# A change to a kernel

A Trainium2 kernel in raw Bass. Each change is traced through the code before it is run; then its result is given, and at the end why.

## The inputs

From the reference program:

~~~python
kernel_name = 'mk_adj_preln_d1_adj_r2_99bdff'
_drawn_inputs = setup_inputs
def setup_inputs(seed: int=0):
    np.random.seed(seed)
    _w = jnp.asarray
    def _rec_inputs():
        import jax
        import jax.numpy as jnp
        _gk = jax.random.key(seed)
        x = 7.22e-05 + 1 * jax.random.normal(jax.random.fold_in(_gk, 1), (16, 512, 512), jnp.float32)
        _a = jax.random.bernoulli(jax.random.fold_in(_gk, 2), 0.00390625, (16, 512, 512))
        _a = jnp.logical_or(_a, jnp.swapaxes(_a, -1, -2))
        _a = jnp.logical_or(_a, jnp.eye(512, dtype=bool))
        adj = _a.astype(jnp.int32)
        return (x, adj)
    x, adj = _rec_inputs()
    def _L0_gnn_setup():
        import jax, jax.numpy as jnp
        import numpy as np
        import math
        D_MODEL = 512
        N_HEADS = 16
        D_HEAD = D_MODEL // N_HEADS
        B, S = (4, 1024)
        key = jax.random.key(seed)
        ks = jax.random.split(key, 10)
        x = jax.random.normal(ks[0], (B, S, D_MODEL), dtype=jnp.float32)
        mask = jax.random.randint(ks[1], (B, S, S), 0, 2, dtype=jnp.int32)
        eye = jnp.eye(S, dtype=jnp.int32)[None]
        mask = jnp.maximum(mask, eye)
        std = 1.0 / math.sqrt(D_MODEL)
        Wq = jax.random.normal(ks[2], (D_MODEL, D_MODEL), dtype=jnp.float32) * std
        Wk = jax.random.normal(ks[3], (D_MODEL, D_MODEL), dtype=jnp.float32) * std
        Wv = jax.random.normal(ks[4], (D_MODEL, D_MODEL), dtype=jnp.float32) * std
        Wo = jax.random.normal(ks[5], (D_MODEL, D_MODEL), dtype=jnp.float32) * std
        bq = jnp.zeros((D_MODEL,), dtype=jnp.float32)
        bk = jnp.zeros((D_MODEL,), dtype=jnp.float32)
        bv = jnp.zeros((D_MODEL,), dtype=jnp.float32)
        bo = jnp.zeros((D_MODEL,), dtype=jnp.float32)
        return {'x': x, 'mask': mask, 'Wq': Wq, 'bq': bq, 'Wk': Wk, 'bk': bk, 'Wv': Wv, 'bv': bv, 'Wo': Wo, 'bo': bo}
    _L0_gnn_all = _L0_gnn_setup()
    _L0_gnn_in = {k: v for k, v in _L0_gnn_all.items() if k in ('Wq', 'bq', 'Wk', 'bk', 'Wv', 'bv', 'Wo', 'bo')}
    del _L0_gnn_all
    return {'x': x, 'adj': adj, 'L0_gnn_Wq': _L0_gnn_in['Wq'], 'L0_gnn_bq': _L0_gnn_in['bq'], 'L0_gnn_Wk': _L0_gnn_in['Wk'], 'L0_gnn_bk': _L0_gnn_in['bk'], 'L0_gnn_Wv': _L0_gnn_in['Wv'], 'L0_gnn_bv': _L0_gnn_in['bv'], 'L0_gnn_Wo': _L0_gnn_in['Wo'], 'L0_gnn_bo': _L0_gnn_in['bo']}
def setup_inputs(seed=0):
    import zlib
    import numpy as np
    out = dict(_drawn_inputs(seed))
    spreads = {'L0_gnn_bq': (0.0, 0.645),
     'L0_gnn_bk': (0.0, 0.8),
     'L0_gnn_bv': (0.0, 0.1),
     'L0_gnn_bo': (0.0, 0.1)}
    factors = {}
    for name, (base, spread) in spreads.items():
        noise = np.random.default_rng([zlib.crc32(name.encode()), seed]).standard_normal(out[name].shape)
        drawn = base * np.exp(spread * noise) if base else spread * noise
        out[name] = jnp.asarray(drawn.astype(out[name].dtype))
    for name, factor in factors.items():
        out[name] = (out[name] * factor).astype(out[name].dtype)
    return out
~~~

## The kernel

This version passes the check below. Parts that the changes do not touch are left out, as marked.

~~~python
from contextlib import ExitStack
import concourse.bass as bass
from concourse import mybir
ALU = mybir.AluOpType
ACT = mybir.ActivationFunctionType
F32 = mybir.dt.float32
F32R = mybir.dt.float32r
BF16 = mybir.dt.bfloat16
I32 = mybir.dt.int32
P = 128
HEADS = 16
# ... lines 12 to 33 stand in the diff
    SCALE = float(DH) ** -0.5
    assert S == NT * P and D == NT * P and DH * GROUP == P
    LOOP_FROM, LOOP_TO = 2, B - 2
    assert (LOOP_TO - LOOP_FROM) % 2 == 0
    x_rows = x.rearrange("b (t p) d -> (b t) p d", p=P)
    adj_rows = adj.rearrange("b (t p) d -> (b t) p d", p=P)
    out_rows = out.rearrange("b (t p) d -> (b t) p d", p=P)
    with ExitStack() as ctx:
        def sb(name, shape, dt):
            return ctx.enter_context(nc.sbuf_tensor(name, shape, dt))
        def sem(name):
            return ctx.enter_context(nc.semaphore(name))
        w_hi = {n: sb(f"w{n}_hi", [P, NT, D], F32R) for n in "qkvo"}
        w_lo = {n: sb(f"w{n}_lo", [P, NT, D], F32R) for n in "qkvo"}
        hT_hi = sb("hT_hi", [P, NT, S], F32R)
        hT_lo = sb("hT_lo", [P, NT, S], F32R)
        q_stack = sb("q_stack", [STACK + 2, NT, GROUP, S], F32R)
        k_stack = sb("k_stack", [STACK + 2, NT, GROUP, S], F32R)
        v_sb = sb("v_sb", [P, 2, NT, D], F32)
# ... lines 53 to 68 stand in the diff
        minus_half = sb("minus_half", [P, 1], F32)
        stats = sb("stats", [P, 6], F32)
        mean_var = sb("mean_var", [P, 2, 2], F32)
        var_eps = sb("var_eps", [P, 2, 1], F32)
        rstd = sb("rstd", [P, 2, 1], F32)
        neg_max = sb("neg_max", [P, 2, 16], F32)
        exp_sum = sb("exp_sum", [P, 2, 16], F32)
        ln_sum = sb("ln_sum", [P, 16], F32)
# ... lines 77 to 93 stand in the diff
        c_in = sem("c_in")
        stats_done, aggr_done = sem("stats_done"), sem("aggr_done")
        var_done, rstd_done, norm_done = sem("var_done"), sem("rstd_done"), sem("norm_done")
        h_turned, h_hi_done, h_lo_done = sem("h_turned"), sem("h_hi_done"), sem("h_lo_done")
        bias_done = sem("bias_done")
        m_turned, m_done = sem("m_turned"), sem("m_done")
        qkv_done, out_done = sem("qkv_done"), sem("out_done")
        qk_hi_done, qk_lo_done = sem("qk_hi_done"), sem("qk_lo_done")
        v_done = sem("v_done")
        scores1, masked_max, exp1_done = sem("scores1"), sem("masked_max"), sem("exp1_done")
# ... lines 104 to 109 stand in the diff
            return isinstance(b, int)
        def have(b):
            return not known(b) or 0 <= b < B
        def due(count):
            return max(count, 0) if known(count) else count
        class Counter:
            def __init__(self, eng, name, step=1):
                self.eng, self.reg, self.step = eng, eng.alloc_register(name), step
            def start(self, value):
                self.eng.reg_mov(self.reg, value)
            def advance(self):
# ... lines 121 to 126 stand in the diff
            for k in range(first, LOOP_FROM):
                block(k, k % 2)
            for counter, value in counters:
                counter.start(value)
            with eng.Fori(LOOP_FROM, LOOP_TO, 2) as k:
                block(k, 0)
                block(k + 1, 1)
            for k in range(LOOP_TO, B + 2):
                block(k, k % 2)
        block = ctx.enter_context(nc.Block())
        @block.sync
        def _(sp):
            next_part = Counter(sp, "next_part")
            def load_x(b, t):
                if have(b):
                    row = 4 * b + t
                    sp.wait_ge(h_turned, due(4 * b + t - 1))
                    sp.dma_start(x_tile[:, t % 2, :], x_rows[bass.ds(row, 1)].rearrange("a p d -> (a p) d")
                                 ).then_inc(x_in[t % 2], 16)
# ... lines 146 to 154 stand in the diff
                    sp.wait_ge(y_out[t % 2], due(16 * (2 * b + t // 2)))
                    sp.dma_start(y_tile[:, t % 2, :], x_rows[bass.ds(row, 1)].rearrange("a p d -> (a p) d")
                                 ).then_inc(y_in[t % 2], 16)
            def store_y(b, t):
                if have(b):
                    row = 4 * b + t
                    sp.wait_ge(y_done, due(4 * b + t + 1))
                    sp.dma_start(out_rows[bass.ds(row, 1)].rearrange("a p d -> (a p) d"), y_tile[:, t % 2, :]
                                 ).then_inc(y_out[t % 2], 16)
            def load_stack(b, i):
                if not have(b):
                    return
                kind, g = QK_ORDER[i]
                stack = q_stack if kind == "q" else k_stack
# ... lines 169 to 197 stand in the diff
                    if u % 4 == 1:
# ... lines 199 to 207 stand in the diff
                if n in "vo":
# ... lines 209 to 218 stand in the diff
                sp.wait_ge(s, 16 * 2 * B)
# ... lines 220 to 226 stand in the diff
            nc.gpsimd.affine_select(out=ident[:], in_=ident[:], compare_op=ALU.not_equal, fill=1.0, base=0,
                                    pattern=[[-1, P]], channel_multiplier=1).then_inc(ident_done, 1)
            pool.wait_ge(ident_done, 3)
            nc.gpsimd.tensor_copy(ident_b[:], ident[:]).then_inc(ident_done, 1)
            pool.wait_ge(small_in, 64)
            def form_rstd(b, t):
                if have(b):
                    pool.wait_ge(aggr_done, due(4 * b + t + 1) if known(b) else next_aggr.reg)
                    if not known(b):
                        next_aggr.advance()
                    nc.gpsimd.tensor_scalar(var_eps[:, t % 2, :], mean_var[:, t % 2, 1:2], LN_EPS, None, ALU.add
                                            ).then_inc(var_done, 1)
                    pool.wait_ge(var_done, due(4 * b + t + 1))
                    nc.gpsimd.tensor_tensor(rstd[:, t % 2, :], var_eps[:, t % 2, :], minus_half[:], ALU.pow
# ... lines 241 to 252 stand in the diff
                    pool.wait_ge(y_in[t % 2], due(16 * (2 * b + t // 2 + 1)))
                    nc.gpsimd.tensor_tensor(y_tile[:, t % 2, :], y_tile[:, t % 2, :], bo_row[:], ALU.add
                                            ).then_inc(y_plus_bo, 1)
            def step(k, parity):
# ... lines 257 to 260 left out
                for t in range(NT):
                    form_bias(k, t)
                for t in range(2):
# ... lines 264 to 276 stand in the diff
                act.wait_ge(w_in[w], 16)
                nc.scalar.activation(w_hi[w][:], probs[:, 4 * (n % 2):4 * (n % 2) + 4, :], ACT.Identity).then_inc(w_hi_done, 1)
            act.wait_ge(w_lo_done, 4)
# ... lines 280 to 285 stand in the diff
                            act.wait_ge(pv_done, due(16 * b + n // 4 - 1))
# ... lines 287 to 334 stand in the diff
                    dve.wait_ge(aggr_done, due(4 * b + t))
                    nc.vector.bn_stats(stats[:], x_tile[:, t % 2, :]).then_inc(stats_done, 1)
                    dve.wait_ge(norm_done, due(4 * b + t - 1))
                    dve.wait_ge(stats_done, due(4 * b + t + 1) if known(b) else next_stats.reg)
                    if not known(b):
                        next_stats.advance()
                    nc.vector.bn_aggr(mean_var[:, t % 2, :], stats[:]).then_inc(aggr_done, 1)
            def normalise(b, t):
                if have(b):
                    dve.wait_ge(rstd_done, due(4 * b + t + 1))
                    nc.vector.tensor_scalar(x_tile[:, t % 2, :], x_tile[:, t % 2, :], mean_var[:, t % 2, 0:1],
                                            rstd[:, t % 2, :], ALU.subtract, ALU.mult).then_inc(norm_done, 1)
            def form_c(b, g):
                dve.wait_ge(ln_done, due(4 * b + g + 1))
                nc.vector.tensor_tensor(c_all[:], neg_max[:, g % 2, :], ln_sum[:], ALU.subtract).then_inc(c_sum_done, 1)
                dve.wait_ge(c_sum_done, due(4 * b + g + 1))
                dve.wait_ge(c_turned, due(4 * b + g))
                nc.vector.tensor_scalar(c_parts[:, 0, :], c_all[:], 1.0 / SCALE, None, ALU.mult).then_inc(c_hi_done, 1)
                dve.wait_ge(c_hi_done, due(4 * b + g + 1))
                nc.vector.scalar_tensor_tensor(out=c_parts[:, 1, :], in0=c_all[:], scalar=1.0 / SCALE,
                                               in1=c_parts[:, 0, :].bitcast(F32), op0=ALU.mult, op1=ALU.subtract
                                               ).then_inc(c_lo_done, 1)
            def take_turn(k, kind, n, rel):
                b = k + rel
                if not have(b):
                    return
# ... lines 361 to 383 stand in the diff
                        col = 4 * j + qt
                        if g == 0 and j == 0:
                            dve.wait_ge(bias_done, due(4 * b + qt + 1))
# ... lines 387 to 407 stand in the diff
                                                    ).then_inc(y_done, 1)
# ... lines 409 to 426 stand in the diff
                    if u == 56: normalise(k + 1, 0)
                    if u == 58: normalise(k + 1, 1)
            for n in range(4):
                w = "qkvo"[n]
                dve.wait_ge(w_hi_done, n + 1)
                nc.vector.tensor_tensor(w_lo[w][:], probs[:, 4 * (n % 2):4 * (n % 2) + 4, :], w_hi[w][:].bitcast(F32),
                                        ALU.subtract).then_inc(w_lo_done, 1)
            dve.wait_ge(small_in, 64)
# ... lines 435 to 437 left out
        def _(pe):
            def wait_tile_out(k, T):
# ... lines 440 to 444 left out
                elif kind == "v":
                    pe.wait_ge(v_done, due(4 * k + n + 1))
                else:
# ... lines 448 to 464 stand in the diff
                return nc.tensor.matmul(acc, w_l, m_h, start=False, stop=(kt == NT - 1))
            def project(k, u):
                T, kt = u // 4, u % 4
                kind, n = TILES[T]
# ... lines 469 to 471 left out
                if kt == 0:
                    wait_tile_out(*((k, T - 2) if T >= 2 else (k - 1, T + 14)))
                    if T == 0:
                        pe.wait_ge(o_hi_done, due(4 * b + 4))
                        pe.wait_ge(o_lo_done, due(4 * b + 4))
                    if T == 4:
                        pe.wait_ge(h_hi_done, due(4 * b + 4))
                        pe.wait_ge(h_lo_done, due(4 * b + 4))
                acc = psP[:, T % 2, :]
                rows = slice(P * n, P * n + P)
                if kind in "qk":
                    last = three_products(acc, w_hi[kind][:, kt, rows], w_lo[kind][:, kt, rows],
                                          hT_hi[:, kt, :], hT_lo[:, kt, :], kt)
                elif kind == "v":
                    last = three_products(acc, hT_hi[:, kt, rows], hT_lo[:, kt, rows],
                                          w_hi["v"][:, kt, :], w_lo["v"][:, kt, :], kt)
                else:
                    last = three_products(acc, oT_hi[:, kt, rows], oT_lo[:, kt, rows],
                                          w_hi["o"][:, kt, :], w_lo["o"][:, kt, :], kt)
                if kt == NT - 1:
                    last.then_inc(out_done if kind == "o" else qkv_done, 1)
            def turn(k, kind, n, rel):
# ... lines 494 to 526 stand in the diff
                        g, kt, j = n // 16, n % 16 // 4, n % 4
# ... lines 528 to 539 stand in the diff
                        g, kt = n // 4, n % 4
                        if kt == 0:
                            pe.wait_ge(o_hi_done, due(4 * b + g))
                            pe.wait_ge(o_lo_done, due(4 * b + g))
# ... lines 544 to 556 stand in the diff
_INS = ['x', 'adj', 'L0_gnn_Wq', 'L0_gnn_bq', 'L0_gnn_Wk', 'L0_gnn_bk', 'L0_gnn_Wv', 'L0_gnn_bv', 'L0_gnn_Wo', 'L0_gnn_bo']
# ... lines 558 to 572 left out
~~~

## The check

Each version is built for the chip and then run in the instruction-level simulator with its race detector on. The run must end, and the outputs must be finite and agree with the reference within bounds. A version can fail by a data race, a semaphore race, a deadlock, NaN or inf, wrong values, a read of memory that it has not written, or a refusal by the build. The simulator fills memory that was never written with NaN and refuses most reads of bytes that still belong to an earlier tile.

## Change 1, to the kernel above

~~~diff
--- before.py
+++ after.py
@@ -12,22 +12,26 @@
 GROUP = 4
 NT = 4
 SLOTS = 64
-S1_AT, S2_AT = 40, 60
-MASKED = -1.0e30
+S1_AT, S2_AT = 34, 60
+MASKED = -2.0 ** 100
 LN_EPS = 1e-5
 STACK = 96
 P_RING = 8
+PE_MASKED = 2
 TILES = ([("o", t) for t in range(4)]
-         + [("q", 0), ("k", 0), ("q", 1), ("k", 1), ("v", 0), ("v", 1), ("q", 2), ("k", 2),
+         + [("q", 0), ("k", 0), ("v", 0), ("q", 1), ("k", 1), ("v", 1), ("q", 2), ("k", 2),
             ("v", 2), ("v", 3), ("q", 3), ("k", 3)])
 QKV_TILES = [x for x in TILES if x[0] != "o"]
 QK_ORDER = [x for x in TILES if x[0] in "qk"]
-TURNS = {1: [("h", 0, 0)], 5: [("h", 1, 0)], 9: [("c", 1, -1)], 11: [("h", 2, 0)], 14: [("h", 3, 0)],
-         25: [("c", 2, -1)], 41: [("c", 3, -1)], 50: [("m", 0, 0)], 54: [("m", 1, 0)],
-         57: [("c", 0, 0)], 58: [("m", 2, 0)], 62: [("m", 3, 0)]}
-TURN_LIST = [x for u in sorted(TURNS) for x in TURNS[u]]
-O_EVAC = {16: 0, 32: 1, 48: 2, 63: 3}
-C_AT = {9: (1, -1), 25: (2, -1), 41: (3, -1), 57: (0, 0)}
+TURNS = {1: [("h", 0, 0)], 5: [("h", 1, 0)], 8: [("c", 1, -1)], 10: [("h", 2, 0)], 13: [("h", 3, 0)],
+         24: [("c", 2, -1)], 40: [("c", 3, -1)], 53: [("m", 0, 0)], 56: [("c", 0, 0)], 61: [("m", 1, 0)]}
+RING = []
+for _u in range(SLOTS):
+    _c = [x for x in TURNS.get(_u, ()) if x[0] == "c"]
+    RING += _c + [("s", _u)] + [x for x in TURNS.get(_u, ()) if x not in _c]
+O_HI_AT = {16: 0, 31: 1, 47: 2, 63: 3}
+O_LO_AT = {17: 0, 32: 1, 48: 2, 63: 3}
+C_AT = {4: (1, -1), 20: (2, -1), 36: (3, -1), 52: (0, 0)}
 def attention_block(nc, x, adj, Wq, bq, Wk, bk, Wv, bv, Wo, bo, out):
     B, S, D = x.shape
     DH = D // HEADS
@@ -53,16 +57,16 @@
         oT_hi = sb("oT_hi", [P, NT, S], F32R)
         oT_lo = sb("oT_lo", [P, NT, S], F32R)
         x_tile = sb("x_tile", [P, 2, D], F32)
-        adj_tile = sb("adj_tile", [P, 2, S], I32)
+        adj_tile = sb("adj_tile", [P, S], I32)
         bias_q = sb("bias_q", [P, NT, S], BF16)
         bias_k = sb("bias_k", [P, NT, S], BF16)
         probs = sb("probs", [P, P_RING, S], F32)
-        part_hi = sb("part_hi", [P, S], F32R)
-        part_lo = sb("part_lo", [P, S], F32R)
+        part_hi = sb("part_hi", [P, 2, S], F32R)
+        part_lo = sb("part_lo", [P, 2, S], F32R)
         y_tile = sb("y_tile", [P, 2, D], F32)
         bq_col = sb("bq_col", [P, NT], F32)
         bk_col = sb("bk_col", [P, NT], F32)
-        bv_row = sb("bv_row", [P, D], F32)
+        bv_col = sb("bv_col", [P, NT], F32)
         bo_row = sb("bo_row", [P, D], F32)
         ident = sb("ident", [P, P], F32)
         ident_b = sb("ident_b", [P, P], BF16)
@@ -77,17 +81,16 @@
         c_all = sb("c_all", [P, 16], F32)
         c_parts = sb("c_parts", [P, 2, 16], F32R)
         c_rows = sb("c_rows", [32, P], F32R)
-        ps1 = ctx.enter_context(nc.psum_tensor("ps1", [P, 2, S], F32))
+        ps1 = ctx.enter_context(nc.psum_tensor("ps1", [P, 3, S], F32))
         ps2 = ctx.enter_context(nc.psum_tensor("ps2", [P, 2, S], F32))
         psP = ctx.enter_context(nc.psum_tensor("psP", [P, 2, S], F32))
         psO = ctx.enter_context(nc.psum_tensor("psO", [P, S], F32))
-        psT = ctx.enter_context(nc.psum_tensor("psT", [P, S], F32))
         w_in = {n: sem(f"w{n}_in") for n in "qkvo"}
         small_in = sem("small_in")
         w_hi_done, w_lo_done = sem("w_hi_done"), sem("w_lo_done")
         ident_done = sem("ident_done")
         x_in = [sem("x_in0"), sem("x_in1")]
-        adj_in = [sem("adj_in0"), sem("adj_in1")]
+        adj_in = sem("adj_in")
         y_in = [sem("y_in0"), sem("y_in1")]
         y_out = [sem("y_out0"), sem("y_out1")]
         stack_in = {"q": sem("q_stack_in"), "k": sem("k_stack_in")}
@@ -104,6 +107,7 @@
         ln_done, c_sum_done, c_hi_done, c_lo_done = sem("ln_done"), sem("c_sum_done"), sem("c_hi_done"), sem("c_lo_done")
         c_turned, c_rows_done = sem("c_turned"), sem("c_rows_done")
         scores2, exp2_done = sem("scores2"), sem("exp2_done")
+        probs_masked = sem("probs_masked")
         pv_done, o_hi_done, o_lo_done = sem("pv_done"), sem("o_hi_done"), sem("o_lo_done")
         y_plus_bo, y_done = sem("y_plus_bo"), sem("y_done")
         def known(b):
@@ -121,6 +125,8 @@
                 self.eng.reg_add(self.reg, self.reg, self.step)
         def pass1(k, u):
             return (k, u - S1_AT) if u >= S1_AT else (k - 1, u + SLOTS - S1_AT)
+        def bank1(item):
+            return ps1[:, RING.index(item) % 3, :]
         def pass2(k, u):
             return (k, u - S2_AT) if u >= S2_AT else (k - 1, u + SLOTS - S2_AT)
         def blocks(eng, block, first=-1, counters=()):
@@ -146,9 +152,9 @@
             def load_adj(b, t):
                 if have(b):
                     row = 4 * b + t
-                    sp.wait_ge(bias_done, due(4 * b + t - 1))
-                    sp.dma_start(adj_tile[:, t % 2, :], adj_rows[bass.ds(row, 1)].rearrange("a p d -> (a p) d")
-                                 ).then_inc(adj_in[t % 2], 16)
+                    sp.wait_ge(bias_done, due(4 * b + t))
+                    sp.dma_start(adj_tile[:], adj_rows[bass.ds(row, 1)].rearrange("a p d -> (a p) d")
+                                 ).then_inc(adj_in, 16)
             def load_y(b, t):
                 if have(b):
                     row = 4 * b + t
@@ -169,29 +175,26 @@
                 lo_row = 64 if kind == "q" else 32
                 sp.wait_ge(scores2, due(64 * (b - 1) + 16 * (g + 1)))
                 sp.wait_ge(qk_hi_done, due(8 * b + i + 1) if known(b) else next_part.reg)
-                for row in (r for r in (0, 32, 64) if r != lo_row):
-                    for j in range(GROUP):
-                        sp.dma_start(stack[row:row + 32, g, j, :].bitcast(F32), part_hi[32 * j:32 * j + 32, :].bitcast(F32)
-                                     ).then_inc(stack_in[kind], 16)
+                hi_rows = [r for r in (0, 32, 64) if r != lo_row]
+                for j in range(GROUP):
+                    sp.dma_start(stack[hi_rows[0]:hi_rows[0] + 32, g, j, :].bitcast(F32),
+                                 part_hi[32 * j:32 * j + 32, i % 2, :].bitcast(F32)).then_inc(stack_in[kind], 16)
                 sp.wait_ge(qk_lo_done, due(8 * b + i + 1) if known(b) else next_part.reg)
                 for j in range(GROUP):
-                    sp.dma_start(stack[lo_row:lo_row + 32, g, j, :].bitcast(F32), part_lo[32 * j:32 * j + 32, :].bitcast(F32)
-                                 ).then_inc(stack_in[kind], 16)
+                    sp.dma_start(stack[lo_row:lo_row + 32, g, j, :].bitcast(F32),
+                                 part_lo[32 * j:32 * j + 32, i % 2, :].bitcast(F32)).then_inc(stack_in[kind], 16)
+                for j in range(GROUP):
+                    sp.dma_start(stack[hi_rows[1]:hi_rows[1] + 32, g, j, :].bitcast(F32),
+                                 part_hi[32 * j:32 * j + 32, i % 2, :].bitcast(F32)).then_inc(stack_in[kind], 16)
                 if not known(b):
                     next_part.advance()
-            def load_c(b, g):
-                if have(b):
-                    sp.wait_ge(c_rows_done, due(4 * b + g + 1))
-                    for part in range(2):
-                        sp.dma_start(q_stack[STACK + part:STACK + part + 1, g, :, :].rearrange("a j (t q) -> a (j t) q", q=P).bitcast(F32),
-                                     c_rows[16 * part:16 * part + 16, :].bitcast(F32)).then_inc(c_in, 16)
             def step(k, parity):
                 for u in range(SLOTS):
-                    if u == 2: load_x(k, 2)
-                    if u == 6: load_x(k, 3)
-                    if u == 16: load_x(k + 1, 0)
-                    if u == 18: load_x(k + 1, 1)
-                    if u in (20, 22, 32, 36): load_adj(k, (20, 22, 32, 36).index(u))
+                    if u == 1: load_x(k, 2)
+                    if u == 5: load_x(k, 3)
+                    if u == 12: load_x(k + 1, 0)
+                    if u == 15: load_x(k + 1, 1)
+                    if u in (20, 31, 35, 39): load_adj(k, (20, 31, 35, 39).index(u))
                     if u < 20 and u % 4 == 1 and u >= 5: store_y(k - 2, (u - 5) // 4)
                     if u in (7, 11): load_y(k - 2, (u + 1) // 4)
                     if u in (44, 46): load_y(k - 1, (u - 44) // 2)
@@ -199,9 +202,6 @@
                         T, b = (u // 4 - 1, k) if u >= 4 else (15, k - 1)
                         if TILES[T][0] in "qk":
                             load_stack(b, QK_ORDER.index(TILES[T]))
-                    if u - 1 in C_AT:
-                        g, rel = C_AT[u - 1]
-                        load_c(k + rel, g)
             step(-1, 1)
             for n, w in (("q", Wq), ("k", Wk), ("v", Wv), ("o", Wo)):
                 at = 4 * ("qkvo".index(n) % 2)
@@ -209,10 +209,10 @@
                     sp.wait_ge(w_lo_done, "qkvo".index(n) - 1)
                 sp.dma_start(probs[:, at:at + 4, :], w.rearrange("(t p) d -> p t d", p=P)).then_inc(w_in[n], 16)
                 if n == "k":
-                    with nc.allow_non_contiguous_dma(reason="two bias vectors, once"):
+                    with nc.allow_non_contiguous_dma(reason="three bias vectors, once"):
                         sp.dma_start(bq_col[:], bq.rearrange("(t p) -> p t", p=P)).then_inc(small_in, 16)
                         sp.dma_start(bk_col[:], bk.rearrange("(t p) -> p t", p=P)).then_inc(small_in, 16)
-                    sp.dma_start(bv_row[:], bv.rearrange("(a d) -> a d", a=1).to_broadcast([P, D])).then_inc(small_in, 16)
+                        sp.dma_start(bv_col[:], bv.rearrange("(t p) -> p t", p=P)).then_inc(small_in, 16)
                     sp.dma_start(bo_row[:], bo.rearrange("(a d) -> a d", a=1).to_broadcast([P, D])).then_inc(small_in, 16)
             blocks(sp, step, first=0, counters=[(next_part, 8 * LOOP_FROM)])
             for s in y_out:
@@ -220,7 +220,7 @@
         @block.gpsimd
         def _(pool):
             next_aggr = Counter(pool, "next_aggr")
-            next_adj = [Counter(pool, f"next_adj{i}", 16) for i in range(2)]
+            next_adj = Counter(pool, "next_adj", 16)
             nc.gpsimd.memset(ident[:], 0.0).then_inc(ident_done, 1)
             nc.gpsimd.memset(minus_half[:], -0.5).then_inc(ident_done, 1)
             pool.wait_ge(ident_done, 2)
@@ -241,12 +241,12 @@
                                             ).then_inc(rstd_done, 1)
             def form_bias(b, t):
                 if have(b):
-                    pool.wait_ge(m_turned, due(4 * b))
+                    pool.wait_ge(m_turned, due(2 * b))
                     pool.wait_ge(masked_max, due(64 * (b - 1) + 48 + 4 * t + 4))
-                    pool.wait_ge(adj_in[t % 2], due(16 * (2 * b + t // 2 + 1)) if known(b) else next_adj[t % 2].reg)
+                    pool.wait_ge(adj_in, due(16 * (4 * b + t + 1)) if known(b) else next_adj.reg)
                     if not known(b):
-                        next_adj[t % 2].advance()
-                    nc.gpsimd.tensor_scalar(bias_q[:, t, :], adj_tile[:, t % 2, :], -MASKED, MASKED, ALU.mult, ALU.add
+                        next_adj.advance()
+                    nc.gpsimd.tensor_scalar(bias_q[:, t, :], adj_tile[:], -MASKED, MASKED, ALU.mult, ALU.add
                                             ).then_inc(bias_done, 1)
             def add_bo(b, t):
                 if have(b):
@@ -264,13 +264,19 @@
                     add_bo(k - 1, t)
                 for t in range(2):
                     form_rstd(k + 1, t)
-            blocks(pool, step, counters=[(next_aggr, 4 * LOOP_FROM + 3)] + [(c, 16 * (2 * LOOP_FROM + 1)) for c in next_adj])
+            blocks(pool, step, counters=[(next_aggr, 4 * LOOP_FROM + 3), (next_adj, 16 * (4 * LOOP_FROM + 1))])
         @block.scalar
         def _(act):
             def wait_stack_loaded(k, i):
                 kind, n = QK_ORDER[i]
                 if have(k):
                     act.wait_ge(stack_in[kind], due(192 * (4 * k + n + 1)))
+            def load_c(b, g):
+                if have(b):
+                    act.wait_ge(c_rows_done, due(4 * b + g + 1))
+                    for part in range(2):
+                        act.dma_start(q_stack[STACK + part:STACK + part + 1, g, :, :].rearrange("a j (t q) -> a (j t) q", q=P).bitcast(F32),
+                                     c_rows[16 * part:16 * part + 16, :].bitcast(F32)).then_inc(c_in, 16)
             nc.scalar.preload_act_table_set("natural_log_exp_and_others")
             for n in range(4):
                 w = "qkvo"[n]
@@ -280,6 +286,34 @@
             act.wait_ge(small_in, 64)
             def step(k, parity):
                 for u in range(SLOTS):
+                    b, n = pass1(k, u - 1) if u else pass1(k - 1, SLOTS - 1)
+                    if have(b):
+                        g, qt, j = n // 16, n % 16 // 4, n % 4
+                        col = 4 * j + qt
+                        act.wait_ge(masked_max, due(64 * b + n + 1))
+                        item = bank1(("s", (u - 1) % SLOTS))
+                        nc.scalar.activation(item, item, ACT.Exp, scale=-1.0,
+                                             bias=neg_max[:, g % 2, col:col + 1],
+                                             accum_out=exp_sum[:, g % 2, col:col + 1]).then_inc(exp1_done, 1)
+                        if n % 16 == 15:
+                            act.wait_ge(exp1_done, due(64 * b + n + 1))
+                            act.wait_ge(c_sum_done, due(4 * b + g))
+                            nc.scalar.activation(ln_sum[:], exp_sum[:, g % 2, :], ACT.Ln).then_inc(ln_done, 1)
+                    if u in O_HI_AT and have(k - 1):
+                        g = O_HI_AT[u]
+                        act.wait_ge(pv_done, due(16 * (k - 1) + 4 * g + 4))
+                        if g == 0:
+                            act.wait_ge(out_done, due(4 * (k - 1)))
+                        nc.scalar.activation(oT_hi[:, g, :], psO[:], ACT.Identity, bias=bv_col[:, g:g + 1]).then_inc(o_hi_done, 1)
+                    if u % 4 == 0:
+                        T, b = (u // 4 - 1, k) if u else (15, k - 1)
+                        kind, n = TILES[T]
+                        if kind in "qk" and have(b):
+                            i = QK_ORDER.index((kind, n))
+                            act.wait_ge(qkv_done, due(12 * b + QKV_TILES.index((kind, n)) + 1))
+                            wait_stack_loaded(*((b, i - 2) if i >= 2 else (b - 1, i + 6)))
+                            bias = (bq_col if kind == "q" else bk_col)[:, n:n + 1]
+                            nc.scalar.activation(part_hi[:, i % 2, :], psP[:, T % 2, :], ACT.Identity, bias=bias).then_inc(qk_hi_done, 1)
                     b, n = pass2(k, u)
                     if have(b):
                         if n % 4 == 0:
@@ -287,48 +321,25 @@
                         act.wait_ge(scores2, due(64 * b + n + 1))
                         nc.scalar.activation(probs[:, n % P_RING, :], ps2[:, n % 2, :], ACT.Exp, scale=SCALE
                                              ).then_inc(exp2_done, 1)
-                    b, n = pass1(k, u - 1) if u else pass1(k - 1, SLOTS - 1)
-                    if have(b):
-                        g, qt, j = n // 16, n % 16 // 4, n % 4
-                        col = 4 * j + qt
-                        act.wait_ge(masked_max, due(64 * b + n + 1))
-                        nc.scalar.activation(ps1[:, n % 2, :], ps1[:, n % 2, :], ACT.Exp, scale=-1.0,
-                                             bias=neg_max[:, g % 2, col:col + 1],
-                                             accum_out=exp_sum[:, g % 2, col:col + 1]).then_inc(exp1_done, 1)
-                        if n % 16 == 15:
-                            act.wait_ge(exp1_done, due(64 * b + n + 1))
-                            act.wait_ge(c_sum_done, due(4 * b + g))
-                            nc.scalar.activation(ln_sum[:], exp_sum[:, g % 2, :], ACT.Ln).then_inc(ln_done, 1)
-                    if u in O_EVAC and have(k - 1):
-                        g = O_EVAC[u]
-                        act.wait_ge(pv_done, due(16 * (k - 1) + 4 * g + 4))
-                        if g == 0:
-                            act.wait_ge(out_done, due(4 * (k - 1)))
-                        nc.scalar.activation(oT_hi[:, g, :], psO[:], ACT.Identity).then_inc(o_hi_done, 1)
+                    for kind, n, rel in TURNS.get(u - 1, ()):
+                        if kind == "c":
+                            load_c(k + rel, n)
                     for kind, n, rel in TURNS.get(u, ()):
                         if kind == "h" and have(k):
                             act.wait_ge(h_turned, due(4 * k + n + 1))
                             if n == 0:
                                 act.wait_ge(qkv_done, due(12 * k))
-                            nc.scalar.activation(hT_hi[:, :, P * n:P * n + P], psT[:].rearrange("p (t q) -> p t q", q=P),
+                            nc.scalar.activation(hT_hi[:, :, P * n:P * n + P], bank1((kind, n, rel)).rearrange("p (t q) -> p t q", q=P),
                                                  ACT.Relu).then_inc(h_hi_done, 1)
-                    if u % 4 == 0:
-                        T, b = (u // 4 - 1, k) if u else (15, k - 1)
-                        kind, n = TILES[T]
-                        if kind in "qk" and have(b):
-                            i = QK_ORDER.index((kind, n))
-                            act.wait_ge(qkv_done, due(12 * b + QKV_TILES.index((kind, n)) + 1))
-                            if i:
-                                wait_stack_loaded(b, i - 1)
-                            else:
-                                wait_stack_loaded(b - 1, 7)
-                            bias = (bq_col if kind == "q" else bk_col)[:, n:n + 1]
-                            nc.scalar.activation(part_hi[:], psP[:, T % 2, :], ACT.Identity, bias=bias).then_inc(qk_hi_done, 1)
             blocks(act, step)
         @block.vector
         def _(dve):
             next_scores, next_stats = Counter(dve, "next_scores"), Counter(dve, "next_stats")
             nc.vector.memset(k_stack[STACK:STACK + 2].bitcast(F32), 1.0)
+            def wait_stack_loaded(k, i):
+                kind, n = QK_ORDER[i]
+                if have(k):
+                    dve.wait_ge(stack_in[kind], due(192 * (4 * k + n + 1)))
             def ln_stats(b, t):
                 if have(b):
                     dve.wait_ge(x_in[t % 2], due(16 * (2 * b + t // 2 + 1)))
@@ -361,23 +372,24 @@
                 if kind == "h":
                     dve.wait_ge(h_hi_done, due(4 * b + n + 1))
                     nc.vector.scalar_tensor_tensor(
-                        out=hT_lo[:, :, P * n:P * n + P], in0=psT[:].rearrange("p (t q) -> p t q", q=P), scalar=0.0,
+                        out=hT_lo[:, :, P * n:P * n + P], in0=bank1((kind, n, rel)).rearrange("p (t q) -> p t q", q=P), scalar=0.0,
                         in1=hT_hi[:, :, P * n:P * n + P].bitcast(F32), op0=ALU.max, op1=ALU.subtract
                     ).then_inc(h_lo_done, 1)
                 elif kind == "m":
-                    dve.wait_ge(m_turned, due(4 * b + n + 1))
-                    dve.wait_ge(scores2, due(64 * (b - 1) + 48 + 4 * n + 4))
-                    nc.vector.tensor_copy(bias_k[:, n, :], psT[:, 0:S // 2].bitcast(BF16)).then_inc(m_done, 1)
+                    dve.wait_ge(m_turned, due(2 * b + n + 1))
+                    dve.wait_ge(scores2, due(64 * (b - 1) + 48 + 8 * n + 8))
+                    dve.wait_ge(probs_masked, due(16 * (b - 1) + 12 + 2 * n + 2))
+                    nc.vector.tensor_copy(bias_k[:, 2 * n:2 * n + 2, :], bank1((kind, n, rel)).bitcast(BF16).rearrange("p (t q) -> p t q", q=S)
+                                          ).then_inc(m_done, 1)
                 else:
                     dve.wait_ge(c_turned, due(4 * b + n + 1))
                     dve.wait_ge(c_in, due(32 * (4 * b + n)))
-                    nc.vector.tensor_copy(c_rows[:], psT[0:32, 0:P]).then_inc(c_rows_done, 1)
+                    nc.vector.tensor_copy(c_rows[:], bank1((kind, n, rel))[0:32, 0:P]).then_inc(c_rows_done, 1)
             def step(k, parity):
                 for u in range(SLOTS):
-                    if u in C_AT:
-                        g, rel = C_AT[u]
-                        if have(k + rel):
-                            form_c(k + rel, g)
+                    for kind, n, rel in TURNS.get(u, ()):
+                        if kind == "c":
+                            take_turn(k, kind, n, rel)
                     b, n = pass1(k, u)
                     if have(b):
                         g, qt, j = n // 16, n % 16 // 4, n % 4
@@ -387,21 +399,38 @@
                         dve.wait_ge(scores1, due(64 * b + n + 1) if known(b) else next_scores.reg)
                         if not known(b):
                             next_scores.advance()
-                        nc.vector.tensor_tensor_reduce(ps1[:, n % 2, :], ps1[:, n % 2, :], bias_q[:, qt, :], -SCALE, 3.0e38,
+                        nc.vector.tensor_tensor_reduce(bank1(("s", u)), bank1(("s", u)), bias_q[:, qt, :], -SCALE, 3.0e38,
                                                        ALU.add, ALU.min, neg_max[:, g % 2, col:col + 1]
                                                        ).then_inc(masked_max, 1)
-                    for kind, n, rel in TURNS.get(u, ()):
-                        take_turn(k, kind, n, rel)
-                    if u in O_EVAC and have(k - 1):
-                        g = O_EVAC[u]
+                    b, n = pass2(k, u - 1) if u else pass2(k - 1, SLOTS - 1)
+                    if have(b) and n % 4 == 3:
+                        at = n % P_RING - 3 + PE_MASKED
+                        count = GROUP - PE_MASKED
+                        keep = bias_k[:, n % 16 // 4, :].unsqueeze(1).to_broadcast([P, count, S])
+                        dve.wait_ge(exp2_done, due(64 * b + n + 1))
+                        nc.vector.scalar_tensor_tensor(out=probs[:, at:at + count, :], in0=keep, scalar=-MASKED,
+                                                       in1=probs[:, at:at + count, :], op0=ALU.add, op1=ALU.min
+                                                       ).then_inc(probs_masked, 1)
+                    if u in C_AT:
+                        g, rel = C_AT[u]
+                        if have(k + rel):
+                            form_c(k + rel, g)
+                    for kind, n, rel in TURNS.get(u - 1, ()):
+                        if kind != "c":
+                            take_turn(k, kind, n, rel)
+                    if u in O_LO_AT and have(k - 1):
+                        g = O_LO_AT[u]
                         dve.wait_ge(o_hi_done, due(4 * (k - 1) + g + 1))
-                        nc.vector.tensor_tensor(oT_lo[:, g, :], psO[:], oT_hi[:, g, :].bitcast(F32), ALU.subtract
+                        nc.vector.scalar_tensor_tensor(out=oT_lo[:, g, :], in0=psO[:], scalar=bv_col[:, g:g + 1],
+                                                       in1=oT_hi[:, g, :].bitcast(F32), op0=ALU.add, op1=ALU.subtract
                                                 ).then_inc(o_lo_done, 1)
-                    if u % 4 == 0:
-                        T, kb = (u // 4 - 1, k) if u else (15, k - 1)
+                    if u % 4 < 2:
+                        T, kb = (u // 4 - 1, k) if u >= 4 else (15, k - 1)
                         kind, n = TILES[T]
                         b = kb - 2 if kind == "o" else kb
-                        if have(b) and kind == "o":
+                        if (kind in "qk") != (u % 4 == 1):
+                            pass
+                        elif have(b) and kind == "o":
                             dve.wait_ge(out_done, due(4 * b + n + 1))
                             dve.wait_ge(y_plus_bo, due(4 * b + n + 1))
                             nc.vector.tensor_tensor(y_tile[:, n % 2, :], psP[:, T % 2, :], y_tile[:, n % 2, :], ALU.add
@@ -409,18 +438,18 @@
                         elif have(b) and kind == "v":
                             dve.wait_ge(qkv_done, due(12 * b + QKV_TILES.index((kind, n)) + 1))
                             dve.wait_ge(pv_done, due(16 * (b - 1)))
-                            nc.vector.tensor_tensor(v_sb[:, parity, n, :], psP[:, T % 2, :], bv_row[:], ALU.add
-                                                    ).then_inc(v_done, 1)
+                            nc.vector.tensor_copy(v_sb[:, parity, n, :], psP[:, T % 2, :]).then_inc(v_done, 1)
                         elif have(b):
                             i = QK_ORDER.index((kind, n))
                             dve.wait_ge(qk_hi_done, due(8 * b + i + 1))
                             bias = (bq_col if kind == "q" else bk_col)[:, n:n + 1]
-                            nc.vector.scalar_tensor_tensor(out=part_lo[:], in0=psP[:, T % 2, :], scalar=bias,
-                                                           in1=part_hi[:].bitcast(F32), op0=ALU.add, op1=ALU.subtract
+                            wait_stack_loaded(*((b, i - 2) if i >= 2 else (b - 1, i + 6)))
+                            nc.vector.scalar_tensor_tensor(out=part_lo[:, i % 2, :], in0=psP[:, T % 2, :], scalar=bias,
+                                                           in1=part_hi[:, i % 2, :].bitcast(F32), op0=ALU.add, op1=ALU.subtract
                                                            ).then_inc(qk_lo_done, 1)
                     if u == 4: ln_stats(k, 2)
                     if u == 7: normalise(k, 2)
-                    if u == 8: ln_stats(k, 3)
+                    if u == 9: ln_stats(k, 3)
                     if u == 12: normalise(k, 3)
                     if u == 52: ln_stats(k + 1, 0)
                     if u == 54: ln_stats(k + 1, 1)
@@ -448,17 +477,30 @@
                     i = QK_ORDER.index((kind, n))
                     pe.wait_ge(qk_hi_done, due(8 * k + i + 1))
                     pe.wait_ge(qk_lo_done, due(8 * k + i + 1))
-            def wait_turn_out(k, i):
-                kind, n, rel = TURN_LIST[i]
-                if not have(k + rel):
+            def wait_bank1(k, item):
+                at = RING.index(item)
+                before = [(k, i) for i in reversed(range(at))] + [(k - 1, i) for i in reversed(range(at, len(RING)))]
+                for kb, i in before:
+                    if i % 3 != at % 3:
+                        continue
+                    if RING[i][0] == "s":
+                        b, n = pass1(kb, RING[i][1])
+                        if have(b):
+                            pe.wait_ge(exp1_done, due(64 * b + n + 1))
+                            return
+                        continue
+                    kind, n, rel = RING[i]
+                    b = kb + rel
+                    if not have(b):
+                        continue
+                    if kind == "h":
+                        pe.wait_ge(h_hi_done, due(4 * b + n + 1))
+                        pe.wait_ge(h_lo_done, due(4 * b + n + 1))
+                    elif kind == "m":
+                        pe.wait_ge(m_done, due(2 * b + n + 1))
+                    else:
+                        pe.wait_ge(c_rows_done, due(4 * b + n + 1))
                     return
-                if kind == "h":
-                    pe.wait_ge(h_hi_done, due(4 * k + n + 1))
-                    pe.wait_ge(h_lo_done, due(4 * k + n + 1))
-                elif kind == "m":
-                    pe.wait_ge(m_done, due(4 * k + n + 1))
-                else:
-                    pe.wait_ge(c_rows_done, due(4 * (k + rel) + n + 1))
             def three_products(acc, w_h, w_l, m_h, m_l, kt):
                 nc.tensor.matmul(acc, w_h, m_h, start=(kt == 0), stop=False)
                 nc.tensor.matmul(acc, w_h, m_l, start=False, stop=False)
@@ -494,33 +536,37 @@
                 b = k + rel
                 if not have(b):
                     return
-                i = TURN_LIST.index((kind, n, rel))
-                wait_turn_out(*((k, i - 1) if i else (k - 1, len(TURN_LIST) - 1)))
+                bank = bank1((kind, n, rel))
+                wait_bank1(k, (kind, n, rel))
                 if kind == "h":
                     pe.wait_ge(norm_done, due(4 * b + n + 1))
                     for t in range(NT):
-                        last = nc.tensor.transpose(psT[:, P * t:P * t + P], x_tile[:, n % 2, P * t:P * t + P], ident[:])
+                        last = nc.tensor.transpose(bank[:, P * t:P * t + P], x_tile[:, n % 2, P * t:P * t + P], ident[:])
                     last.then_inc(h_turned, 1)
                 elif kind == "m":
                     pe.wait_ge(bias_done, due(4 * b + 4))
-                    for t in range(NT):
-                        last = nc.tensor.transpose(psT[:, 64 * t:64 * t + 64].bitcast(BF16),
-                                                   bias_q[:, t, P * n:P * n + P], ident_b[:])
+                    for i in range(2 * NT):
+                        key_tile, t = 2 * n + i // NT, i % NT
+                        last = nc.tensor.transpose(bank[:, 64 * i:64 * i + 64].bitcast(BF16),
+                                                   bias_q[:, t, P * key_tile:P * key_tile + P], ident_b[:])
                     last.then_inc(m_turned, 1)
                 else:
                     pe.wait_ge(c_lo_done, due(4 * b + n + 1))
-                    nc.tensor.transpose(psT[0:32, 0:P], c_parts[:].rearrange("p a n -> p (a n)").bitcast(F32), ident[:]
+                    nc.tensor.transpose(bank[0:32, 0:P], c_parts[:].rearrange("p a n -> p (a n)").bitcast(F32), ident[:]
                                         ).then_inc(c_turned, 1)
             def step(k, parity):
                 for u in range(SLOTS):
+                    for kind, n, rel in TURNS.get(u, ()):
+                        if kind == "c":
+                            turn(k, kind, n, rel)
                     b, n = pass1(k, u)
                     if have(b):
                         g, qt, j = n // 16, n % 16 // 4, n % 4
                         if n % 16 == 0:
                             pe.wait_ge(stack_in["q"], due(192 * (4 * b + g + 1)))
                             pe.wait_ge(stack_in["k"], due(192 * (4 * b + g + 1)))
-                        pe.wait_ge(exp1_done, due(64 * b + n - 1))
-                        nc.tensor.matmul(ps1[:, n % 2, :], q_stack[0:STACK, g, j, P * qt:P * qt + P],
+                        wait_bank1(k, ("s", u))
+                        nc.tensor.matmul(bank1(("s", u)), q_stack[0:STACK, g, j, P * qt:P * qt + P],
                                          k_stack[0:STACK, g, j, :], start=True, stop=True).then_inc(scores1, 1)
                     b, n = pass2(k, u)
                     if have(b):
@@ -528,12 +574,13 @@
                         if n % 16 == 0:
                             pe.wait_ge(c_in, due(32 * (4 * b + g + 1)))
                         if g == 0 and j == 0:
-                            pe.wait_ge(m_done, due(4 * b + kt + 1))
+                            pe.wait_ge(m_done, due(2 * b + kt // 2 + 1))
                         pe.wait_ge(exp2_done, due(64 * b + n - 1))
-                        nc.tensor.matmul(ps2[:, n % 2, :], k_stack[:, g, j, P * kt:P * kt + P], q_stack[:, g, j, :],
-                                         start=True, stop=False)
-                        nc.tensor.matmul(ps2[:, n % 2, :], ident_b[:], bias_k[:, kt, :], start=False, stop=True
-                                         ).then_inc(scores2, 1)
+                        last = nc.tensor.matmul(ps2[:, n % 2, :], k_stack[:, g, j, P * kt:P * kt + P], q_stack[:, g, j, :],
+                                                start=True, stop=(j >= PE_MASKED))
+                        if j < PE_MASKED:
+                            last = nc.tensor.matmul(ps2[:, n % 2, :], ident_b[:], bias_k[:, kt, :], start=False, stop=True)
+                        last.then_inc(scores2, 1)
                     project(k, u)
                     if u % 4 == 2 and have(k - 1):
                         b, n = k - 1, u // 4
@@ -544,13 +591,15 @@
                         if g == 0:
                             pe.wait_ge(v_done, due(4 * b + kt + 1))
                         pe.wait_ge(exp2_done, due(64 * b + 4 * n + 4))
+                        pe.wait_ge(probs_masked, due(16 * b + n + 1))
                         for j in range(GROUP):
                             at = DH * (GROUP * g + j)
                             last = nc.tensor.matmul(psO[32 * j:32 * j + 32, :], v_sb[:, 1 - parity, kt, at:at + DH],
                                                     probs[:, (4 * n + j) % P_RING, :], start=(kt == 0), stop=(kt == NT - 1))
                         last.then_inc(pv_done, 1)
                     for kind, n, rel in TURNS.get(u, ()):
-                        turn(k, kind, n, rel)
+                        if kind != "c":
+                            turn(k, kind, n, rel)
             pe.wait_ge(ident_done, 4)
             pe.wait_ge(w_lo_done, 4)
             blocks(pe, step)
~~~

### Trace

1. The diff in order.
 - Constants: `S1_AT` 40→34, `MASKED` = -2^100, `PE_MASKED = 2`, `TILES` reordered, 10 turns, `RING`, evacuation tables, `C_AT`.
 - SBUF: `adj_tile` single, `part_hi`/`part_lo` double, `bv_row`→`bv_col`.
 - PSUM: `ps1` 3 banks, `psT` gone.
 - Semaphores: one `adj_in`; new `probs_masked`.
 - SP: load slots, 12 stack DMAs in three groups, `load_c` moved to the scalar queue.
 - Pool: `m_turned` 2 per block, one `next_adj`.
 - Scalar: step reordered, `bv` in `oT_hi`.
 - Vector: masking of `probs`, later turns, q/k low parts at `u % 4 == 1`, plain `v_sb` copy.
 - PE: `wait_bank1`, paired mask transposes, conditional mask matmul.

2. Space. PSUM: 3+2+2+1 = 8 banks, as before (2+2+2+1+1). SBUF per partition: -2048 (adj) +4096 (parts) -2048+16 (bv) = +16 B. Weights, hT, stacks, v and oT take 180224; x, adj, biases, probs, parts and y 43008; the small tensors about 3950. The sum is about 227180 against 229376 active bytes. The earlier version used 16 less, so the 208 KiB figure cannot be the binding limit here. It fits.

3. Ring. `RING` has 64+10 = 74 items. Late indices: s61 = 70, m1 = 71, s62 = 72, s63 = 73; banks 1, 2, 0, 1. The next block restarts with s0 = 0, s1 = 1, h0 = 2. Does the wrap break the reuse wait, since 74 is no multiple of 3? `before` searches downward in k, then k-1 from the end down to `at`, matching `i % 3`. s0 finds s62, s1 finds s63, h0 finds m1: exactly the latest users. In the loop k≥2, so k-1 items with rel -1 have b≥0 and exist; at the ends `have` skips items that never ran. Each wait names the last consumer: `exp1_done`, both h counts, `m_done`, or `c_rows_done`. Closed.

4. Could the ring deadlock? s(u) waits at the nearest on s(u-2), whose exp runs on scalar step u-1, needing only vector step u-2. Around u=53: s53, m0, s54, s55, c0, s56. c0 waits for m0's copy, vector step 54. s56 waits for s54, exp at scalar step 55. s4 waits for h0, scalar step 1 and vector step 2. s10 waits for c1, copied first in vector step 8. s1 waits for s63, first in scalar step 0. Every edge points backwards.

5. c path. Group 1 of b=k-1 ends at n=31, u=1; Ln at scalar step 2, `form_c` at 4, transpose at 8, `c_rows` copy at vector 8, `load_c` at scalar 9, use at u=12 (n=16). Group 0: n=15 at u=49, Ln 50, form 52, turn 56, load 57, use 60. Does the scalar DMA overwrite rows 96–97 still being read? `c_rows_done` follows a PE transpose issued after the old block's pass-2 matmuls, and the Trainium skill's TensorE page says matmuls complete in program order. `c_rows` reuse waits on `c_in` at 32 per group, the full count of two DMAs.

6. Masks. `bias_done` gives 4 per block. `load_adj(b,t)` waits for 4b+t, so the sole buffer has been read; `next_adj` starts at 16·9 for b=2, t=0, matching the known formula. `form_bias` waits for `masked_max` through n=48+4t+3, u=21..33, and pass 1 of the new block needs it from u=34: ordered. m transposes: eight of 64 words fill 512; copying 1024 bf16 into tiles 2n, 2n+1 matches `key_tile`. The Trainium skill's PSUM page permits bf16 reads, and each transpose is an even, aligned run. m0 at vector 54 overwrites tiles 0,1: it waits for scores2 n=55 (u=51) and masking number 14 (vector 52). m1 needs n=63, u=59, masked at vector 60; copied at 62. PE waits 2b+1 for kt 0,1 and 2b+2 for kt 2.

7. Masking on the vector engine. n%8 = 3 or 7 gives `at` = 2 or 6, two slots, j = 2,3; PE masks j = 0,1, and `stop=(j >= PE_MASKED)` closes those groups. Values: bias is 0 or -2^100, exact in bf16; adding 2^100 gives 2^100 or 0; min gives p or 0. Does the vector read `bias_k` before its copy is done? `exp2_done` follows a score that waited on `m_done`. PV n at u=4n+2 waits `probs_masked` 16b+n+1, produced at vector step 4n; for n=0, `pass2(k-1, 63)` gives n=3. Refill by scalar waits `pv_done`, after the masking. Closed.

8. Parts and stacks. i%2 is 0 for q and 1 for k, and both writers wait for i-2 of the same kind, 192 = 12·16. For i<2 that is (b-1, i+6). The next load of a kind cannot start before, so no early fill of the semaphore. Stack reuse: group 2 of q loads at 45, needing scores2 n=47, u=43; group 3 at 61, needing u=59. Pass-1 needs are u=34, 50, 2, 18; evacuations end at 25, 37, 49, 1. `psP` reuse: T waits T-2, evacuated by 4(T-1)+1, and `wait_tile_out` names both parts.

9. Bias of v. The probabilities of a row are normalised by the c rows, so adding bv after PV is the same sum. Feature 128g+p sits on partition p, matching `bv_col[:, g]`. `small_in` still totals four DMAs, 64, waited by scalar and vector. psO: evacuations 16/17, 31/32, 47/48, 63/63 precede PV starts 18, 34, 50, 2, with both counts waited; `out_done` covers `oT` at u=16, out-projection ending at u=15.

10. LayerNorm and pool. h2 turns at 10 after `normalise` at 7, h3 at 13 after 12; hT is complete by vector 14, before T=4. `load_x` waits on `h_turned`. `next_scores` must start at n=30 now; its start value stands in left-out lines, so this cannot be read. The sp counter order is unchanged: (1,7) is 16.

11. Weighing. No fault emerges. The riskiest new access is the in-place masking of `probs`, closed by `pe.wait_ge(probs_masked, due(16 * b + n + 1))`; next the ring wrap, closed by the backward search. The residual risk is the unseen counter start and the broadcast operand form. The forecast is a pass.

Verdict before the run: it passes the check (chance of passing: 80 in 100).

### Result

The version passed the check.

## Why change 1 passed

A near version failed with a data race:

~~~text
PsumBankConflict: PSUM bank conflict (core 0): Activation READ(ps1) and the earlier PE WRITE(ps1) both use PSUM bank 1, partitions 0-31, and nothing orders them: the earlier instruction is PE instruction #90 and engine Activation is only synchronized with PE instructions through #86.
Prior Instruction I-6375 :  PE Matmult wait:S[h_lo_done]>=4 out=[dt.float32@ps1_set+512:[[1536, 128], [1, 512]]] in=[dt.float32r@k_stack_set+512:[[8192, 96], [1, 512]], dt.float32r@q_stack_set+512:[[8192, 96], [1, 128]]] start_tensor_calc=True stop_tensor_calc=True tile_size=(128, 128) tile_position=(0, 0)  update:S[scores1]++1
[cut]
~~~

From that version to this one (the hunks that bear on the fault; 15 others are left out):

~~~diff
--- before.py
+++ after.py
@@ -295,5 +292,6 @@
                         col = 4 * j + qt
                         act.wait_ge(masked_max, due(64 * b + n + 1))
-                        nc.scalar.activation(bank1(("s", u)), bank1(("s", u)), ACT.Exp, scale=-1.0,
+                        item = bank1(("s", (u - 1) % SLOTS))
+                        nc.scalar.activation(item, item, ACT.Exp, scale=-1.0,
                                              bias=neg_max[:, g % 2, col:col + 1],
                                              accum_out=exp_sum[:, g % 2, col:col + 1]).then_inc(exp1_done, 1)
~~~

The easiest break is the scalar exponential. In step `u` it handles the score from `pass1(k, u - 1)`, while PE in step `u` already writes `bank1(("s", u))`. With the old `ps1[:, n % 2, :]` the bank followed the score number. With the ring it follows the step, so the activation must name the previous step's item. `item = bank1(("s", (u - 1) % SLOTS))` does so, and at `u` = 0 it gives `("s", 63)`. `masked_max` then orders that bank behind PE and the vector engine.

The near version had `bank1(("s", u))` there and, in hunks left out above, `S1_AT` 39 and another turn table, so its ring numbers differ from those of the trace. Its first exponential, at `u` = 40, waited for score 0's `masked_max`, score 0 lying in bank 0, but read ring item 46, bank 1. PE was writing score 1 into bank 1. The message fits: output `ps1_set+512` is bank 1, `k_stack_set+512` is j = 1, and the wait `h_lo_done` >= 4 is that of ring item 19 (the last h turn), also bank 1. Nothing waited by the activation covers that matmul.

The rule is in the message: two engines in one bank and partitions need an order. The Trainium skill's PSUM page says the same of the chip.

The trace in hindsight. The forecast was right. Steps 3 and 4 decided the ring: 74 items, the wrap's banks and the backward waits recount correctly. Step 4 places the exponential one step after its score but never quotes `item`, so the line on which the near version broke went unchecked, and step 3's `exp1_done` as last consumer rests on it. Step 11 named the `probs` masking as the riskiest access; it is sound, but not where the near version failed. Step 10 left the start of `next_scores` to lines not printed. The pass settles that for the checker, together with the space total and the broadcast operand form.

To carry over. When PSUM banks go from an index by item to a ring by issue step, check that every consumer running a step later names the bank of the earlier step, including at the wrap, besides checking the reuse waits.
